# A change to a kernel

A Trainium2 kernel in raw Bass. Each change is traced through the code before it is run; then its result is given, and at the end why.

## The inputs

From the reference program:

~~~python
kernel_name = 'mk_decoder_preln_d1_seqx_r8_1c11e7'
~~~

The reference program's inputs, by name, type and shape:

~~~text
x: float32 [16, 256, 128]
ctx_1024: float32 [16, 1601, 128]
L0_attn_Wqkv: float32 [8, 24]
L0_attn_bqkv: float32 [24]
L0_attn_Wr: float32 [128, 128]
L0_attn_br: float32 [128]
L0_xattn_W: float32 [128, 128]
L0_xattn_b: float32 [128]
L0_ffn_gate_w: float32 [8, 128]
L0_ffn_gate_bias: float32 [8]
L0_ffn_w1: float32 [8, 256, 128]
L0_ffn_w2: float32 [8, 128, 256]
L0_ffn_w3: float32 [8, 256, 128]
L0_ffn_sw1: float32 [256, 128]
L0_ffn_sw2: float32 [128, 256]
L0_ffn_sw3: float32 [256, 128]
~~~

## The kernel

This version passes the check below. Parts that the changes do not touch are left out, as marked.

~~~python
from contextlib import ExitStack
import numpy as np
import concourse.bass as bass
from concourse import mybir
ALU = mybir.AluOpType
ACT = mybir.ActivationFunctionType
AX = mybir.AxisListType
F32 = mybir.dt.float32
F32R = mybir.dt.float32r
BF16 = mybir.dt.bfloat16
U32 = mybir.dt.uint32
P = 128
B, S, D = 16, 256, 128
T = S // P
NT = B * T
H = 16
HE = D // H
HA = 2
HG = H // HA
NG = 4
M = 1601
MB = M // P
MR = M - MB * P
MF = MB * P
NB = MB + 1
H0 = 7 * P
MF3 = H0 + 512
TAIL = M - MF3
HW = (H0, M - H0)
E = 8
INTER = 256
NE = E + 1
WS = NE * 2 * INTER // B
EPS = 1e-5
SCALE = float(1.0 / np.sqrt(np.float32(HE)))
NEG = -1.0e30
TERMS_Q = ((0, 3), (0, 2), (0, 1))
QROWS = 48
KROWS = 51
C_ID, C_MASK, C_U, C_ONE, C_CNT, C_BV, C_BR, C_BIAS, C_GB, C_IOTA, C_END = 0, 128, 256, 384, 512, 544, 672, 800, 804, 812, 820
def decoder_kernel(nc, x, ctx, ctxT, consts, wq, wk, wv, wr, wx, gate, w13, w2, out):
    with ExitStack() as stack:
        def sb(name, shape, dt=F32):
            return stack.enter_context(nc.sbuf_tensor(name, shape, dt))
        def sem(name):
            return stack.enter_context(nc.semaphore(name))
        ps = stack.enter_context(nc.psum_tensor("banks", [P, 8, 512], F32))
        dq = nc.dram_tensor("stack_parts", [2, HA, 3, P // HA, S], BF16).ap()
        dm = nc.dram_tensor("max_parts", [3, H, S], BF16).ap()
        cst = sb("cst", [P, C_END])
        ident_bf = sb("ident_bf", [P, P], BF16)
        mask_bf = sb("mask_bf", [P, NG, P], BF16)
        half = sb("half", [P, 2 * T])
        wq_sb, wk_sb, wv_sb = sb("wq_sb", [P, P]), sb("wk_sb", [P, P]), sb("wv_sb", [P, P])
        wr_sb, wx_sb = sb("wr_sb", [P, P]), sb("wx_sb", [P, P])
        gate_sb = sb("gate_sb", [P, E])
        w13_raw = sb("w13_raw", [P, NE, 2 * INTER])
        w13_hi = sb("w13_hi", [P, NE, 2 * INTER], F32R)
        w13_lo = sb("w13_lo", [P, NE, 2 * INTER], F32R)
        w2_sb = sb("w2_sb", [P, NE, INTER // P, D])
        ident = cst[:, C_ID:C_ID + P]
        upper = cst[:, C_U:C_U + P]
        ones = cst[:, C_ONE:C_ONE + P]
        xall = sb("xall", [P, NT, D])
        st = sb("st", [P, T, 6])
        mv = sb("mv", [P, T, 2])
        rstd = sb("rstd", [P, 2, T])
# ... lines 68 to 87 left out
        prob = [sb(f"prob{n}", [P, 3 * 512]) for n in range(2)]
# ... lines 89 to 100 left out
        xprob = [sb(f"xprob{n}", [P, 7 * P]) for n in range(2)]
# ... lines 102 to 104 left out
        s = {n: sem(n) for n in (
# ... lines 106 to 116 left out
            "half_done", "w2_in", "w13_hi_done", "w13_lo_done", "xt_sb", "xmin_done", "xdiff_done", "xc_done", "xw_step", "xden_done", "xw_done", "out_done")}
        def apart(eng, name, value):
            eng.wait_ge(s[name], value)
            eng.sem_inc(passed[eng.engine], 1)
        passed = {e.engine: sem(f"passed_{n}") for n, e in (("dve", nc.vector), ("pool", nc.gpsimd), ("sp", nc.sync))}
        def flat(b0, n):
            return ps[:].rearrange("p b n -> p (b n)")[:, b0 * 512:b0 * 512 + n]
        def heads4(c0):
            return [4 * c0 + c for c in range(4)]
        xn3, xn3T = sb("xn3", [P, D]), sb("xn3T", [P, P])
        x3_hi, x3_lo = sb("x3_hi", [P, P], F32R), sb("x3_lo", [P, P], F32R)
        lmax, esum, erec = sb("lmax", [P, 1]), sb("esum", [P, 1]), sb("erec", [P, 1])
        ex, sc, biased, top = sb("ex", [P, E]), sb("sc", [P, E]), sb("biased", [P, E]), sb("top", [P, 8])
        topi, topf, oh = sb("topi", [P, 8], U32), sb("topf", [P, 2]), sb("oh", [P, E])
        comb = sb("comb", [P, NE])
        hs = [sb(f"hs{n}", [P, INTER]) for n in range(2)]
        h = [sb(f"h{n}", [P, INTER]) for n in range(2)]
        hT = [sb(f"hT{n}", [P, INTER]) for n in range(2)]
        for n in ("ln3_stats", "ln3_aggr", "ln3_eps", "ln3_rstd", "xn3_done", "xn3T_ps", "xn3T_sb", "lg_ps", "lmax_done", "ex_done",
                  "rt", "comb_init", "comb_done", "xT_split", "up_ps", "silu_done", "h_done", "hT_ps", "hT_sb", "y_ps", "y_done"):
            s[n] = sem(n)
        def over_tiles(eng, tile):
            tile(0, False)
            with eng.Fori(1, NT) as k:
                tile(k, True)
        def moe_pe(pe):
            pe.wait_ge(s["w13_lo_done"], B)
            pe.wait_ge(s["w2_in"], 16)
            pe.wait_ge(s["x3_done"], 4 * B)
            pe.wait_ge(s["oT_sb"], 2 * B)
            def tile(k, later):
                pe.wait_ge(s["xn3_done"], k + 1)
                if later:
                    pe.wait_ge(s["y_done"], k)
                pe.transpose(ps[:, 0, 0:P], xn3[:], ident).then_inc(s["xn3T_ps"], 1)
                pe.wait_ge(s["xn3T_sb"], k + 1)
                pe.matmul(ps[:, 1, 0:E], lhsT=xn3T[:], rhs=gate_sb[:], start=True, stop=True).then_inc(s["lg_ps"], 1)
                pe.wait_ge(s["xT_split"], 2 * k + 2)
                def up(e):
                    if e >= 2:
                        pe.wait_ge(s["h_done"], NE * k + e - 1)
                        pe.wait_ge(s["silu_done"], NE * k + e - 1)
                    for n, (a, b) in enumerate(((x3_hi, w13_hi), (x3_hi, w13_lo), (x3_lo, w13_hi))):
                        mm = pe.matmul(ps[:, 2 + e % 2, :], lhsT=a[:], rhs=b[:, e, :], start=(n == 0), stop=(n == 2))
                    mm.then_inc(s["up_ps"], 1)
                up(0)
                for e in range(NE):
                    if e + 1 < NE:
                        up(e + 1)
                    pe.wait_ge(s["h_done"], NE * k + e + 1)
                    if e >= 2:
                        pe.wait_ge(s["hT_sb"], NE * k + e - 1)
                    for c in range(2):
                        mm = pe.transpose(ps[:, 4 + e % 2, c * P:(c + 1) * P], h[e % 2][:, c * P:(c + 1) * P], ident)
                    mm.then_inc(s["hT_ps"], 1)
                    pe.wait_ge(s["hT_sb"], NE * k + e + 1)
                    for c in range(2):
                        mm = pe.matmul(ps[:, 6, 0:D], lhsT=hT[e % 2][:, c * P:(c + 1) * P], rhs=w2_sb[:, e, c, :],
                                       start=(e == 0 and c == 0), stop=(e == NE - 1 and c == 1))
                mm.then_inc(s["y_ps"], 1)
            over_tiles(pe, tile)
        def moe_act(act):
            def tile(k, later):
                act.wait_ge(s["xn3T_ps"], k + 1)
                act.copy(xn3T[:], ps[:, 0, 0:P]).then_inc(s["xn3T_sb"], 1)
                act.wait_ge(s["lmax_done"], k + 1)
                act.activation(ex[:], ps[:, 1, 0:E], ACT.Exp, bias=lmax[:], accum_out=esum[:]).then_inc(s["ex_done"], 1)
                for e in range(NE):
                    act.wait_ge(s["up_ps"], NE * k + e + 1)
                    if e >= 2:
                        act.wait_ge(s["h_done"], NE * k + e - 1)
                    act.activation(hs[e % 2][:], ps[:, 2 + e % 2, 0:INTER], ACT.Silu).then_inc(s["silu_done"], 1)
                    act.wait_ge(s["hT_ps"], NE * k + e + 1)
                    act.copy(hT[e % 2][:], ps[:, 4 + e % 2, 0:INTER]).then_inc(s["hT_sb"], 1)
            over_tiles(act, tile)
        def moe_dve(dve):
            dve.memset(comb[:], 1.0).then_inc(s["comb_init"], 1)
            dve.wait_ge(s["comb_init"], 1)
            dve.wait_ge(s["x3_done"], 4 * B)
            def tile(k, later):
                if later:
                    apart(dve, "xn3_done", k)
                dve.bn_stats(st[:, 0, :], xall[:, bass.ds(k, 1), :]).then_inc(s["ln3_stats"], 1)
                apart(dve, "ln3_stats", k + 1)
                dve.bn_aggr(mv[:, 0, :], st[:, 0, :]).then_inc(s["ln3_aggr"], 1)
                dve.wait_ge(s["ln3_rstd"], k + 1)
                dve.tensor_scalar(xn3[:].unsqueeze(1), xall[:, bass.ds(k, 1), :], mv[:, 0, 0:1], rstd[:, 1, 0:1], ALU.subtract, ALU.mult
                                  ).then_inc(s["xn3_done"], 1)
                dve.wait_ge(s["lg_ps"], k + 1)
                dve.tensor_reduce(lmax[:], ps[:, 1, 0:E], AX.X, ALU.max, negate=True).then_inc(s["lmax_done"], 1)
                dve.wait_ge(s["ex_done"], k + 1)
                dve.reciprocal(erec[:], esum[:]).then_inc(s["rt"], 1)
                dve.wait_ge(s["rt"], 8 * k + 1)
                dve.tensor_scalar(sc[:], ex[:], erec[:], None, ALU.mult).then_inc(s["rt"], 1)
                dve.wait_ge(s["rt"], 8 * k + 2)
                dve.tensor_tensor(biased[:], sc[:], cst[:, C_GB:C_GB + E], ALU.add).then_inc(s["rt"], 1)
                apart(dve, "rt", 8 * k + 3)
                dve.max(top[:], biased[:]).then_inc(s["rt"], 1)
                apart(dve, "rt", 8 * k + 4)
                dve.max_index(topi[:], top[:], biased[:]).then_inc(s["rt"], 1)
                dve.wait_ge(s["rt"], 8 * k + 5)
                dve.tensor_copy(topf[:], topi[:, 0:2]).then_inc(s["rt"], 1)
                dve.wait_ge(s["rt"], 8 * k + 6)
                iota = cst[:, C_IOTA:C_IOTA + E]
                dve.tensor_scalar(oh[:], iota, topf[:, 0:1], None, ALU.is_equal).then_inc(s["rt"], 1)
                dve.wait_ge(s["rt"], 8 * k + 7)
                dve.scalar_tensor_tensor(oh[:], iota, topf[:, 1:2], oh[:], ALU.is_equal, ALU.add).then_inc(s["rt"], 1)
                dve.wait_ge(s["rt"], 8 * k + 8)
                if later:
                    dve.wait_ge(s["y_ps"], k)
                dve.tensor_tensor(comb[:, 0:E], oh[:], sc[:], ALU.mult).then_inc(s["comb_done"], 1)
                dve.wait_ge(s["comb_done"], k + 1)
                for e in range(NE):
                    dve.wait_ge(s["silu_done"], NE * k + e + 1)
                    if e >= 2:
                        dve.wait_ge(s["hT_ps"], NE * k + e - 1)
                    dve.scalar_tensor_tensor(h[e % 2][:], ps[:, 2 + e % 2, INTER:2 * INTER], comb[:, e:e + 1], hs[e % 2][:],
                                             ALU.mult, ALU.mult).then_inc(s["h_done"], 1)
                dve.wait_ge(s["y_ps"], k + 1)
                dve.tensor_tensor(xall[:, bass.ds(k, 1), :], ps[:, 6, 0:D].unsqueeze(1), xall[:, bass.ds(k, 1), :], ALU.add
                                  ).then_inc(s["y_done"], 1)
            over_tiles(dve, tile)
        def moe_pool(pool):
            pool.wait_ge(s["x3_done"], 4 * B)
            def tile(k, later):
                apart(pool, "ln3_aggr", k + 1)
                pool.tensor_scalar(rstd[:, 0, 0:1], mv[:, 0, 1:2], EPS, None, ALU.add).then_inc(s["ln3_eps"], 1)
                pool.wait_ge(s["ln3_eps"], k + 1)
                pool.tensor_tensor(rstd[:, 1, 0:1], rstd[:, 0, 0:1], half[:, 0:1], ALU.pow).then_inc(s["ln3_rstd"], 1)
                apart(pool, "xn3T_sb", k + 1)
                if later:
                    apart(pool, "y_ps", k)
                pool.tensor_copy(x3_hi[:], xn3T[:]).then_inc(s["xT_split"], 1)
                pool.wait_ge(s["xT_split"], 2 * k + 1)
                pool.tensor_tensor(x3_lo[:], xn3T[:], x3_hi[:].bitcast(F32), ALU.subtract).then_inc(s["xT_split"], 1)
            over_tiles(pool, tile)
        block = stack.enter_context(nc.Block())
        def batches(step):
            def run(eng):
                step(-1, False, False, True)
                step(0, True, False, True)
                with eng.Fori(1, B - 1) as i:
                    step(i, True, True, True)
                step(B - 1, True, True, False)
                step(B, False, True, False)
            return run
        UNITS = [(t, hf) for t in range(T) for hf in range(2)]
        @block.sync
        def _(sp):
            xt = x.rearrange("b (t p) d -> p (b t) d", p=P)
            sp.dma_start(xall[:, 0:2 * T, :], xt[:, 0:2 * T, :]).then_inc(s["x_first_in"], 16)
            sp.dma_start(cst[:], consts).then_inc(s["consts_in"], 16)
            for dst, src in ((wq_sb, wq), (wk_sb, wk), (wv_sb, wv), (wr_sb, wr), (wx_sb, wx), (gate_sb, gate)):
                sp.dma_start(dst[:], src).then_inc(s["weights_in"], 16)
            sp.dma_start(infoT[:], ctxT[0]).then_inc(s["infoT_in"], 16)
            sp.dma_start(xall[:, 2 * T:NT, :], xt[:, 2 * T:NT, :]).then_inc(s["x_in"], 16)
            sp.dma_start(w13_raw[:], w13.rearrange("e p n -> p e n")).then_inc(s["w13_in"], 16)
            sp.dma_start(w2_sb[:], w2).then_inc(s["w2_in"], 16)
            def step(i, new, old, nxt):
                if new and old:
                    apart(sp, "info_hi_done", 2 * i)
                    apart(sp, "info_lo_done", i)
                    sp.dma_start(infoT[:], ctxT[bass.ds(i, 1)].rearrange("o d m -> (o d) m")).then_inc(s["infoT_in"], 16)
                if new:
                    apart(sp, "msplit_step", 4 * i + 4)
                    sp.dma_start(dm.rearrange("c h t -> h c t"), mparts[:]).then_inc(s["mparts_out"], 16)
                    apart(sp, "mparts_out", 16 * i + 16)
                    for a in range(HA):
                        sp.dma_start(qst[64 * a + QROWS:64 * a + KROWS].rearrange("r g t -> r (g t)"),
                                     dm[:, a * HG:(a + 1) * HG, :].rearrange("c g t -> c (g t)")
                                     ).then_inc(s["mrows_in"], 16)
                if nxt:
                    apart(sp, "split_step", 4 * i + 8)
                    for z in range(2):
                        for a in range(HA):
                            sp.dma_start(dq[z, a].rearrange("c p t -> p c t"), parts[64 * a:64 * a + 64, :, z, :]
                                         ).then_inc(s["parts_out"], 16)
                    apart(sp, "parts_out", 64 * i + 128)
                if new:
                    if old:
                        apart(sp, "xpv_ps", 4 * i)
                    sp.dma_start(info[:, 0:MB, :], ctx[bass.ds(i, 1), 0:MF, :].rearrange("o (m p) d -> p (o m) d", p=P)
                                 ).then_inc(s["info_in"], 16)
                    sp.dma_start(info[0:MR, MB, :], ctx[bass.ds(i, 1), MF:M, :].rearrange("o p d -> (o p) d")
                                 ).then_inc(s["info_in"], 16)
                if nxt:
                    rows = dq.rearrange("z a c (e g) t -> z a (c e) (g t)", e=HE)
                    for a in range(HA):
                        if new:
                            apart(sp, "gamma_ps", 12 * i + 6 * a + 6)
                        r = 64 * a
                        for n in (3, 2, 1):
                            sp.dma_start(qst[r:r + n * HE].rearrange("r g t -> r (g t)"), rows[0, a, 0:n * HE]
                                         ).then_inc(s["stack_in"], 16)
                            for m in range(n):
                                sp.dma_start(kst[r + m * HE:r + (m + 1) * HE].rearrange("r g t -> r (g t)"),
                                             rows[1, a, (3 - n) * HE:(4 - n) * HE]).then_inc(s["stack_in"], 16)
                            r += n * HE
            batches(step)(sp)
            out_tiles = out.rearrange("b (t p) d -> p (b t) d", p=P)
            sp.wait_ge(s["y_done"], NT)
            sp.dma_start(out_tiles, xall[:]).then_inc(s["out_done"], 16)
            sp.wait_ge(s["out_done"], 16)
        @block.tensor
        def _(pe):
            pe.wait_ge(s["consts_in"], 16)
            pe.wait_ge(s["weights_in"], 16 * 6)
            pe.wait_ge(s["const_done"], 3)
            def step(i, new, old, nxt):
                j, f = i - 1, i + 1
                def alpha(u0, u1):
# ... lines 328 to 509 left out
        def _(act):
            act.wait_ge(s["consts_in"], 16)
            def step(i, new, old, nxt):
# ... lines 513 to 534 left out
                def cross_exp(u):
                    t, hf = UNITS[u]
                    act.wait_ge(s["xmax_done"], 4 * j + u + 1)
                    if u >= 2:
                        act.wait_ge(s["xt_ps"], 8 * j + 2 * u - 2)
                    act.activation(xprob[hf][:, 0:HW[hf]], flat(0, HW[hf]), ACT.Exp, bias=xmax[:, u:u + 1],
                                   accum_out=xsum[:, u:u + 1]).then_inc(s["xexp_done"], 1)
# ... lines 542 to 565 left out
                def p_exp(n):
                    for kind in range(3):
                        v = 3 * n + kind
                        act.wait_ge(s["gamma_ps"], 12 * i + v + 1)
                        if kind == 0 and n >= 2:
                            act.wait_ge(s["pv_ps"], NG * i + n - 1)
                        act.activation(prob[n % 2][:, kind * 512:(kind + 1) * 512], ps[:, 5 + v % 2, :], ACT.Exp, scale=SCALE
                                       ).then_inc(s["p_exp"], 1)
                if new:
                    p_exp(0)
                if old:
                    cross_copy(3)
                if new:
# ... lines 579 to 581 left out
                    if old:
                        act.wait_ge(s["xs_ps"], 4 * i)
                    act.copy(info_hi[:], infoT[:, 0:MF3]).then_inc(s["info_hi_done"], 1)
                    act.copy(info_tail[:], infoT[:, MF3:M]).then_inc(s["info_hi_done"], 1)
                    if not old:
                        act.wait_ge(s["w13_in"], 16)
                    w = w13_hi[:].rearrange("p e n -> p (e n)")
                    act.copy(w[:, bass.ds(i * WS, WS)], w13_raw[:].rearrange("p e n -> p (e n)")[:, bass.ds(i * WS, WS)]
# ... lines 590 to 593 left out
        def _(dve):
            dve.wait_ge(s["consts_in"], 16)
            dve.tensor_copy(ident_bf[:], ident).then_inc(s["const_done"], 1)
            dve.tensor_copy(mask_bf[:], cst[:, C_MASK:C_MASK + P].unsqueeze(1).to_broadcast([P, NG, P])).then_inc(s["const_done"], 1)
            dve.memset(vaug[:], 1.0)
            dve.memset(xprob[1][:], 0.0)
            dve.memset(kst[:], 1.0).then_inc(s["const_done"], 1)
            dve.wait_ge(s["const_done"], 3)
            def step(i, new, old, nxt):
                j, f = i - 1, i + 1
                def normalised(b, mvt, r, dst, rs, done):
                    dve.wait_ge(s[rs], b + 1)
                    for t in range(T):
                        dve.tensor_scalar(dst[:, t:t + 1, :], xall[:, bass.ds(2 * b + t, 1), :], mvt[:, t, 0:1], r[:, 1, t:t + 1],
                                          ALU.subtract, ALU.mult).then_inc(s[done], 1)
                def statistics(b, stt, mvt, stats, aggr):
                    for t in range(T):
                        dve.bn_stats(stt[:, t, :], xall[:, bass.ds(2 * b + t, 1), :]).then_inc(s[stats], 1)
                    apart(dve, stats, 2 * b + 2)
                    for t in range(T):
                        dve.bn_aggr(mvt[:, t, :], stt[:, t, :]).then_inc(s[aggr], 1)
# ... lines 615 to 628 left out
                def cross_max(u):
                    t, hf = UNITS[u]
                    dve.wait_ge(s["xs_ps"], 4 * j + u + 1)
                    dve.tensor_reduce(xmax[:, u:u + 1], flat(0, HW[hf]), AX.X, ALU.max, negate=True).then_inc(s["xmax_done"], 1)
                def three_parts(name, count, src, rest, dst):
                    dve.tensor_copy(dst[:, 0], src).then_inc(s[name], 1)
                    dve.wait_ge(s[name], 4 * count + 1)
                    dve.tensor_tensor(rest, src, dst[:, 0], ALU.subtract).then_inc(s[name], 1)
                    dve.wait_ge(s[name], 4 * count + 2)
                    dve.tensor_copy(dst[:, 1], rest).then_inc(s[name], 1)
                    dve.wait_ge(s[name], 4 * count + 3)
                    dve.tensor_tensor(dst[:, 2], rest, dst[:, 1], ALU.subtract).then_inc(s[name], 1)
# ... lines 641 to 729 left out
        def _(pool):
# ... lines 731 to 733 left out
            def inverse_deviation(b, mvt, r, aggr, eps, rs):
                apart(pool, aggr, 2 * b + 2)
                pool.tensor_scalar(r[:, 0, :], mvt[:, :, 1], EPS, None, ALU.add).then_inc(s[eps], 1)
                pool.wait_ge(s[eps], b + 1)
                pool.tensor_tensor(r[:, 1, :], r[:, 0, :], half[:, 0:T], ALU.pow).then_inc(s[rs], 1)
            def step(i, new, old, nxt):
                j, f = i - 1, i + 1
                if nxt:
                    inverse_deviation(f, mv, rstd, "ln1_aggr", "ln1_eps", "ln1_rstd")
                if old:
                    pool.wait_ge(s["rden_done"], j + 1)
                    pool.wait_ge(s["num_done"], j + 1)
                    pool.tensor_tensor(on[:].rearrange("p t (h e) -> p (t h) e", e=HE), num[:].rearrange("p t (h e) -> p (t h) e", e=HE),
                                       rden[:].rearrange("p t h -> p (t h)").unsqueeze(2).to_broadcast([P, T * H, HE]), ALU.mult
                                       ).then_inc(s["on_done"], 1)
                if old:
                    inverse_deviation(j, mv2, rstd2, "ln2_aggr", "ln2_eps", "ln2_rstd")
                if new:
                    pool.tensor_tensor(xb[:], xall[:, bass.ds(2 * i, T), :],
                                       cst[:, C_BR:C_BR + D].unsqueeze(1).to_broadcast([P, T, D]), ALU.add).then_inc(s["xb_done"], 1)
                if new:
                    pool.wait_ge(s["em_done"], i + 1)
                    pool.tensor_tensor(emc[:].rearrange("p t h -> p (t h)"), em[:].rearrange("p t h -> p (t h)"), cst[:, C_CNT:C_CNT + T * H],
                                       ALU.mult).then_inc(s["emc_done"], 1)
                    pool.wait_ge(s["sv_sb"], i + 1)
                    pool.tensor_tensor(emsv[:].rearrange("p t (h e) -> p (t h) e", e=HE), sv[:].rearrange("p t (h e) -> p (t h) e", e=HE),
                                       em[:].rearrange("p t h -> p (t h)").unsqueeze(2).to_broadcast([P, T * H, HE]), ALU.mult
                                       ).then_inc(s["emsv_done"], 1)
                if old:
                    pool.wait_ge(s["xmin_done"], j + 1)
                    n2 = xmax[:].rearrange("p (t f) -> p t f", f=2)
                    pool.tensor_tensor(xdiff[:].rearrange("p (t f) -> p t f", f=2), xmin[:].unsqueeze(2).to_broadcast([P, T, 2]), n2,
                                       ALU.subtract).then_inc(s["xdiff_done"], 1)
                    pool.wait_ge(s["xc_done"], j + 1)
                    pool.tensor_tensor(xcs[:], xc[:], xsum[:], ALU.mult).then_inc(s["xw_step"], 1)
                    pool.wait_ge(s["xw_step"], j + 1)
                    cs = xcs[:].rearrange("p (t f) -> p t f", f=2)
                    pool.tensor_tensor(xden[:], cs[:, :, 0], cs[:, :, 1], ALU.add).then_inc(s["xden_done"], 1)
                    pool.wait_ge(s["xrec_done"], j + 1)
                    pool.tensor_tensor(xw[:].rearrange("p (t f) -> p t f", f=2), xc[:].rearrange("p (t f) -> p t f", f=2),
                                       xrec[:].unsqueeze(2).to_broadcast([P, T, 2]), ALU.mult).then_inc(s["xw_done"], 1)
                if new:
                    for n in range(NG):
                        for kind in range(3):
                            apart(pool, "p_exp", 12 * i + 3 * n + kind + 1)
                            v = prob[n % 2][:, kind * 512:(kind + 1) * 512]
                            if kind < 2:
                                v = v.rearrange("p (c q) -> p c q", c=2)[:, :, 0:P]
                            else:
                                v = v.rearrange("p (c q) -> p c q", c=4)
                            pool.affine_select(out=v, in_=v, compare_op=ALU.is_gt, fill=0.0, base=0,
                                               pattern=[[0, 4 if kind == 2 else 2], [1, P]], channel_multiplier=-1
                                               ).then_inc(s["p_masked"], 1)
                    pool.wait_ge(s["info_hi_done"], 2 * i + 2)
                    pool.tensor_tensor(info_lo[:], infoT[:, 0:MF3], info_hi[:].bitcast(F32), ALU.subtract).then_inc(s["info_lo_done"], 1)
                    pool.wait_ge(s["w13_hi_done"], i + 1)
                    cols = bass.ds(i * WS, WS)
                    pool.tensor_tensor(w13_lo[:].rearrange("p e n -> p (e n)")[:, cols], w13_raw[:].rearrange("p e n -> p (e n)")[:, cols],
                                       w13_hi[:].rearrange("p e n -> p (e n)").bitcast(F32)[:, cols], ALU.subtract
                                       ).then_inc(s["w13_lo_done"], 1)
            batches(step)(pool)
            moe_pool(pool)
def constants(bv, br, bq, bk, bx, gate_bias):
# ... lines 797 to 808 left out
    c[:, C_IOTA:C_IOTA + E] = np.arange(E)
    return c
def kernel(**inputs):
    import concourse.bacc as bacc
    from concourse.bass_utils import run_bass_kernel_spmd
    a = {n: np.asarray(v) for n, v in inputs.items()}
    wqkv, bqkv = a["L0_attn_Wqkv"], a["L0_attn_bqkv"]
    heads = np.arange(H)
    wq, wk, wv = (np.zeros((P, P), np.float32) for _ in range(3))
    for h in heads:
        rows = slice(h * HE, (h + 1) * HE)
        col = (h // HG) * 64 + np.arange(HE) * HG + h % HG
        wq[rows, col] = wqkv[:, 0:HE]
        wk[rows, col] = wqkv[:, HE:2 * HE]
        wv[rows, rows] = wqkv[:, 2 * HE:]
    order = lambda b: np.tile(np.repeat(b, HG), HA)
    consts = constants(np.tile(bqkv[2 * HE:], H), a["L0_attn_br"], order(bqkv[0:HE]), order(bqkv[HE:2 * HE]), a["L0_xattn_b"],
                       a["L0_ffn_gate_bias"])
    w1 = np.concatenate([a["L0_ffn_w1"], a["L0_ffn_sw1"][None]])
    w3 = np.concatenate([a["L0_ffn_w3"], a["L0_ffn_sw3"][None]])
    w2 = np.concatenate([a["L0_ffn_w2"], a["L0_ffn_sw2"][None]])
    arrays = {
        "x": a["x"], "ctx": a["ctx_1024"], "ctxT": a["ctx_1024"].transpose(0, 2, 1), "consts": consts,
        "wq": wq, "wk": wk, "wv": wv, "wr": a["L0_attn_Wr"], "wx": a["L0_xattn_W"].T, "gate": a["L0_ffn_gate_w"].T,
        "w13": np.concatenate([w1, w3], axis=1).transpose(0, 2, 1),
        "w2": w2.reshape(NE, D, INTER // P, P).transpose(3, 0, 2, 1),
    }
    arrays = {f"in_{n}": np.ascontiguousarray(v) for n, v in arrays.items()}
    nc = bacc.Bacc("TRN2", target_bir_lowering=False, num_devices=1)
    args = [nc.dram_tensor(n, v.shape, mybir.dt.from_np(v.dtype), kind="ExternalInput").ap() for n, v in arrays.items()]
    out = nc.dram_tensor("out", (B, S, D), F32, kind="ExternalOutput").ap()
    decoder_kernel(nc, *args, out)
    r = run_bass_kernel_spmd(nc, [arrays], core_ids=[0])
    return r.results[0]["out"]
~~~

## The check

Each version is built for the chip and then run in the instruction-level simulator with its race detector on. The run must end, and the outputs must be finite and agree with the reference within bounds. A version can fail by a data race, a semaphore race, a deadlock, NaN or inf, wrong values, a read of memory that it has not written, or a refusal by the build. The simulator fills memory that was never written with NaN and refuses most reads of bytes that still belong to an earlier tile.

## Change 1, to the kernel above

~~~diff
--- before.py
+++ after.py
@@ -29,12 +29,14 @@
 HW = (H0, M - H0)
 E = 8
 INTER = 256
+GT = 4
+GN = GT * P
+NGR = NT // GT
 NE = E + 1
 WS = NE * 2 * INTER // B
 EPS = 1e-5
 SCALE = float(1.0 / np.sqrt(np.float32(HE)))
 NEG = -1.0e30
-TERMS_Q = ((0, 3), (0, 2), (0, 1))
 QROWS = 48
 KROWS = 51
 C_ID, C_MASK, C_U, C_ONE, C_CNT, C_BV, C_BR, C_BIAS, C_GB, C_IOTA, C_END = 0, 128, 256, 384, 512, 544, 672, 800, 804, 812, 820
@@ -54,7 +56,7 @@
         wq_sb, wk_sb, wv_sb = sb("wq_sb", [P, P]), sb("wk_sb", [P, P]), sb("wv_sb", [P, P])
         wr_sb, wx_sb = sb("wr_sb", [P, P]), sb("wx_sb", [P, P])
         gate_sb = sb("gate_sb", [P, E])
-        w13_raw = sb("w13_raw", [P, NE, 2 * INTER])
+        w13_raw = sb("w13_raw", [P, WS])
         w13_hi = sb("w13_hi", [P, NE, 2 * INTER], F32R)
         w13_lo = sb("w13_lo", [P, NE, 2 * INTER], F32R)
         w2_sb = sb("w2_sb", [P, NE, INTER // P, D])
@@ -121,135 +123,229 @@
         passed = {e.engine: sem(f"passed_{n}") for n, e in (("dve", nc.vector), ("pool", nc.gpsimd), ("sp", nc.sync))}
         def flat(b0, n):
             return ps[:].rearrange("p b n -> p (b n)")[:, b0 * 512:b0 * 512 + n]
-        def heads4(c0):
-            return [4 * c0 + c for c in range(4)]
-        xn3, xn3T = sb("xn3", [P, D]), sb("xn3T", [P, P])
-        x3_hi, x3_lo = sb("x3_hi", [P, P], F32R), sb("x3_lo", [P, P], F32R)
-        lmax, esum, erec = sb("lmax", [P, 1]), sb("esum", [P, 1]), sb("erec", [P, 1])
-        ex, sc, biased, top = sb("ex", [P, E]), sb("sc", [P, E]), sb("biased", [P, E]), sb("top", [P, 8])
-        topi, topf, oh = sb("topi", [P, 8], U32), sb("topf", [P, 2]), sb("oh", [P, E])
-        comb = sb("comb", [P, NE])
-        hs = [sb(f"hs{n}", [P, INTER]) for n in range(2)]
-        h = [sb(f"h{n}", [P, INTER]) for n in range(2)]
-        hT = [sb(f"hT{n}", [P, INTER]) for n in range(2)]
-        for n in ("ln3_stats", "ln3_aggr", "ln3_eps", "ln3_rstd", "xn3_done", "xn3T_ps", "xn3T_sb", "lg_ps", "lmax_done", "ex_done",
-                  "rt", "comb_init", "comb_done", "xT_split", "up_ps", "silu_done", "h_done", "hT_ps", "hT_sb", "y_ps", "y_done"):
+        xn3 = xprob[0][:, 0:GN].rearrange("p (t d) -> p t d", t=GT)
+        xn3T = xprob[1][:, 0:GN]
+        x3_hi, x3_lo = sb("x3_hi", [P, NT * P], F32R), sb("x3_lo", [P, NT * P], F32R)
+        st3, mv3, rstd3 = sb("st3", [P, GT, 6]), sb("mv3", [P, GT, 2]), sb("rstd3", [P, 2, GT])
+        logit, ex, sc, biased, eq, oh1, oh2, comb = (sb(n, [P, NT, E]) for n in
+                                                     ("logit", "ex", "sc", "biased", "eq", "oh1", "oh2", "comb"))
+        lmax, esum, erec, m1, i1, m2, i2 = (sb(n, [P, NT]) for n in ("lmax", "esum", "erec", "m1", "i1", "m2", "i2"))
+        comb_g = sb("comb_g", [P, GT, E])
+        sil = [prob[z][:, 2 * GN:3 * GN] for z in range(2)]
+        h = [[prob[n][:, z * GN:(z + 1) * GN] for z in range(2)] for n in range(2)]
+        for n in ("ln3_stats", "ln3_aggr", "ln3_eps", "ln3_rstd", "xn3_done", "xn3T_ps", "xn3T_sb", "x3_lo_done", "lg_ps", "lg_sb",
+                  "route", "ex_done", "comb_done", "comb_g_done",
+                  "up_ps", "silu_done", "h_done", "y_ps", "shared_done", "acc_done"):
             s[n] = sem(n)
-        def over_tiles(eng, tile):
-            tile(0, False)
-            with eng.Fori(1, NT) as k:
-                tile(k, True)
+        def shared_pass(step):
+            def run(eng):
+                step(-1, False, True, False)
+                step(0, True, True, False)
+                with eng.Fori(1, NGR - 1) as g:
+                    step(g, True, True, True)
+                step(NGR - 1, True, False, True)
+            return run
+        def routed_pass(eng, group):
+            group(0, False)
+            with eng.Fori(1, NGR) as g:
+                group(g, True)
         def moe_pe(pe):
             pe.wait_ge(s["w13_lo_done"], B)
             pe.wait_ge(s["w2_in"], 16)
             pe.wait_ge(s["x3_done"], 4 * B)
+            pe.wait_ge(s["xt_sb"], 8 * B)
             pe.wait_ge(s["oT_sb"], 2 * B)
-            def tile(k, later):
-                pe.wait_ge(s["xn3_done"], k + 1)
-                if later:
-                    pe.wait_ge(s["y_done"], k)
-                pe.transpose(ps[:, 0, 0:P], xn3[:], ident).then_inc(s["xn3T_ps"], 1)
-                pe.wait_ge(s["xn3T_sb"], k + 1)
-                pe.matmul(ps[:, 1, 0:E], lhsT=xn3T[:], rhs=gate_sb[:], start=True, stop=True).then_inc(s["lg_ps"], 1)
-                pe.wait_ge(s["xT_split"], 2 * k + 2)
-                def up(e):
-                    if e >= 2:
-                        pe.wait_ge(s["h_done"], NE * k + e - 1)
-                        pe.wait_ge(s["silu_done"], NE * k + e - 1)
-                    for n, (a, b) in enumerate(((x3_hi, w13_hi), (x3_hi, w13_lo), (x3_lo, w13_hi))):
-                        mm = pe.matmul(ps[:, 2 + e % 2, :], lhsT=a[:], rhs=b[:, e, :], start=(n == 0), stop=(n == 2))
+            pe.wait_ge(s["p_exp"], 12 * B)
+            def up(u, g, e, later):
+                for z in range(2):
+                    if later:
+                        pe.wait_ge(s["h_done"], 2 * u - 1 + z)
+                    for half_w in range(2):
+                        w = slice(half_w * INTER + z * P, half_w * INTER + (z + 1) * P)
+                        for n, (a, b) in enumerate(((w13_hi, x3_hi), (w13_lo, x3_hi), (w13_hi, x3_lo))):
+                            mm = pe.matmul(ps[:, 2 * z + half_w, :], lhsT=a[:, e, w], rhs=b[:, bass.ds(g * GN, GN)],
+                                           start=(n == 0), stop=(n == 2))
                     mm.then_inc(s["up_ps"], 1)
-                up(0)
-                for e in range(NE):
-                    if e + 1 < NE:
-                        up(e + 1)
-                    pe.wait_ge(s["h_done"], NE * k + e + 1)
-                    if e >= 2:
-                        pe.wait_ge(s["hT_sb"], NE * k + e - 1)
-                    for c in range(2):
-                        mm = pe.transpose(ps[:, 4 + e % 2, c * P:(c + 1) * P], h[e % 2][:, c * P:(c + 1) * P], ident)
-                    mm.then_inc(s["hT_ps"], 1)
-                    pe.wait_ge(s["hT_sb"], NE * k + e + 1)
-                    for c in range(2):
-                        mm = pe.matmul(ps[:, 6, 0:D], lhsT=hT[e % 2][:, c * P:(c + 1) * P], rhs=w2_sb[:, e, c, :],
-                                       start=(e == 0 and c == 0), stop=(e == NE - 1 and c == 1))
+            def down(u, e, n):
+                pe.wait_ge(s["h_done"], 2 * u + 2)
+                for t in range(GT):
+                    for z in range(2):
+                        mm = pe.matmul(ps[:, 6 + n, t * D:(t + 1) * D], lhsT=h[n][z][:, t * P:(t + 1) * P], rhs=w2_sb[:, e, z, :],
+                                       start=(z == 0), stop=(z == 1))
                 mm.then_inc(s["y_ps"], 1)
-            over_tiles(pe, tile)
+            def step(g, new, nxt, later):
+                f = g + 1
+                if new:
+                    pe.wait_ge(s["x3_lo_done"], g + 1)
+                    up(g, g, E, later)
+                if nxt:
+                    pe.wait_ge(s["xn3_done"], GT * f + GT)
+                    if new:
+                        pe.wait_ge(s["xn3T_sb"], 2 * f)
+                    for t in range(GT):
+                        mm = pe.transpose(ps[:, 4, t * P:(t + 1) * P], xn3[:, t, :], ident)
+                    mm.then_inc(s["xn3T_ps"], 1)
+                if new:
+                    if later:
+                        pe.wait_ge(s["shared_done"], g)
+                    down(g, E, 0)
+                if nxt:
+                    pe.wait_ge(s["xn3T_sb"], 2 * f + 2)
+                    if new:
+                        pe.wait_ge(s["lg_sb"], f)
+                    for t in range(GT):
+                        mm = pe.matmul(ps[:, 5, t * E:(t + 1) * E], lhsT=xn3T[:, t * P:(t + 1) * P], rhs=gate_sb[:],
+                                       start=True, stop=True)
+                    mm.then_inc(s["lg_ps"], 1)
+            shared_pass(step)(pe)
+            def group(g, later):
+                for e in range(E):
+                    r = E * g + e
+                    up(NGR + r, g, e, True)
+                    if e == 0 and later or e >= 3:
+                        pe.wait_ge(s["acc_done"], GT * (r - 2))
+                    elif later:
+                        pe.wait_ge(s["acc_done"], GT * (r - 2))
+                    elif e == 1:
+                        pe.wait_ge(s["shared_done"], NGR)
+                    if e or later:
+                        down(NGR + r - 1, (e - 1) % E, (e - 1) % 2)
+            routed_pass(pe, group)
+            pe.wait_ge(s["acc_done"], GT * (E * NGR - 2))
+            down(NGR + E * NGR - 1, E - 1, 1)
         def moe_act(act):
-            def tile(k, later):
-                act.wait_ge(s["xn3T_ps"], k + 1)
-                act.copy(xn3T[:], ps[:, 0, 0:P]).then_inc(s["xn3T_sb"], 1)
-                act.wait_ge(s["lmax_done"], k + 1)
-                act.activation(ex[:], ps[:, 1, 0:E], ACT.Exp, bias=lmax[:], accum_out=esum[:]).then_inc(s["ex_done"], 1)
-                for e in range(NE):
-                    act.wait_ge(s["up_ps"], NE * k + e + 1)
-                    if e >= 2:
-                        act.wait_ge(s["h_done"], NE * k + e - 1)
-                    act.activation(hs[e % 2][:], ps[:, 2 + e % 2, 0:INTER], ACT.Silu).then_inc(s["silu_done"], 1)
-                    act.wait_ge(s["hT_ps"], NE * k + e + 1)
-                    act.copy(hT[e % 2][:], ps[:, 4 + e % 2, 0:INTER]).then_inc(s["hT_sb"], 1)
-            over_tiles(act, tile)
+            def silu(u, later):
+                for z in range(2):
+                    act.wait_ge(s["up_ps"], 2 * u + z + 1)
+                    if later:
+                        act.wait_ge(s["h_done"], 2 * u - 1 + z)
+                    act.activation(sil[z], ps[:, 2 * z, :], ACT.Silu).then_inc(s["silu_done"], 1)
+            def step(g, new, nxt, later):
+                f = g + 1
+                if new:
+                    silu(g, later)
+                if nxt:
+                    act.wait_ge(s["xn3T_ps"], f + 1)
+                    if new:
+                        act.wait_ge(s["lg_ps"], f)
+                        act.wait_ge(s["x3_lo_done"], f)
+                    act.copy(xn3T, ps[:, 4, :]).then_inc(s["xn3T_sb"], 1)
+                    act.copy(x3_hi[:, bass.ds(f * GN, GN)], ps[:, 4, :]).then_inc(s["xn3T_sb"], 1)
+            act.wait_ge(s["pv_ps"], NG * B)
+            act.wait_ge(s["xt_ps"], 8 * B)
+            shared_pass(step)(act)
+            act.wait_ge(s["route"], 2)
+            act.activation(ex[:], biased[:], ACT.Exp).then_inc(s["ex_done"], 1)
+            def group(g, later):
+                for e in range(E):
+                    silu(NGR + E * g + e, True)
+            routed_pass(act, group)
         def moe_dve(dve):
-            dve.memset(comb[:], 1.0).then_inc(s["comb_init"], 1)
-            dve.wait_ge(s["comb_init"], 1)
-            dve.wait_ge(s["x3_done"], 4 * B)
-            def tile(k, later):
-                if later:
-                    apart(dve, "xn3_done", k)
-                dve.bn_stats(st[:, 0, :], xall[:, bass.ds(k, 1), :]).then_inc(s["ln3_stats"], 1)
-                apart(dve, "ln3_stats", k + 1)
-                dve.bn_aggr(mv[:, 0, :], st[:, 0, :]).then_inc(s["ln3_aggr"], 1)
-                dve.wait_ge(s["ln3_rstd"], k + 1)
-                dve.tensor_scalar(xn3[:].unsqueeze(1), xall[:, bass.ds(k, 1), :], mv[:, 0, 0:1], rstd[:, 1, 0:1], ALU.subtract, ALU.mult
-                                  ).then_inc(s["xn3_done"], 1)
-                dve.wait_ge(s["lg_ps"], k + 1)
-                dve.tensor_reduce(lmax[:], ps[:, 1, 0:E], AX.X, ALU.max, negate=True).then_inc(s["lmax_done"], 1)
-                dve.wait_ge(s["ex_done"], k + 1)
-                dve.reciprocal(erec[:], esum[:]).then_inc(s["rt"], 1)
-                dve.wait_ge(s["rt"], 8 * k + 1)
-                dve.tensor_scalar(sc[:], ex[:], erec[:], None, ALU.mult).then_inc(s["rt"], 1)
-                dve.wait_ge(s["rt"], 8 * k + 2)
-                dve.tensor_tensor(biased[:], sc[:], cst[:, C_GB:C_GB + E], ALU.add).then_inc(s["rt"], 1)
-                apart(dve, "rt", 8 * k + 3)
-                dve.max(top[:], biased[:]).then_inc(s["rt"], 1)
-                apart(dve, "rt", 8 * k + 4)
-                dve.max_index(topi[:], top[:], biased[:]).then_inc(s["rt"], 1)
-                dve.wait_ge(s["rt"], 8 * k + 5)
-                dve.tensor_copy(topf[:], topi[:, 0:2]).then_inc(s["rt"], 1)
-                dve.wait_ge(s["rt"], 8 * k + 6)
-                iota = cst[:, C_IOTA:C_IOTA + E]
-                dve.tensor_scalar(oh[:], iota, topf[:, 0:1], None, ALU.is_equal).then_inc(s["rt"], 1)
-                dve.wait_ge(s["rt"], 8 * k + 7)
-                dve.scalar_tensor_tensor(oh[:], iota, topf[:, 1:2], oh[:], ALU.is_equal, ALU.add).then_inc(s["rt"], 1)
-                dve.wait_ge(s["rt"], 8 * k + 8)
-                if later:
-                    dve.wait_ge(s["y_ps"], k)
-                dve.tensor_tensor(comb[:, 0:E], oh[:], sc[:], ALU.mult).then_inc(s["comb_done"], 1)
-                dve.wait_ge(s["comb_done"], k + 1)
-                for e in range(NE):
-                    dve.wait_ge(s["silu_done"], NE * k + e + 1)
-                    if e >= 2:
-                        dve.wait_ge(s["hT_ps"], NE * k + e - 1)
-                    dve.scalar_tensor_tensor(h[e % 2][:], ps[:, 2 + e % 2, INTER:2 * INTER], comb[:, e:e + 1], hs[e % 2][:],
-                                             ALU.mult, ALU.mult).then_inc(s["h_done"], 1)
-                dve.wait_ge(s["y_ps"], k + 1)
-                dve.tensor_tensor(xall[:, bass.ds(k, 1), :], ps[:, 6, 0:D].unsqueeze(1), xall[:, bass.ds(k, 1), :], ALU.add
-                                  ).then_inc(s["y_done"], 1)
-            over_tiles(dve, tile)
+            dve.wait_ge(s["xt_ps"], 8 * B)
+            apart(dve, "x3_done", 4 * B)
+            def hidden(u, n, read):
+                if read is not None:
+                    dve.wait_ge(s["y_ps"], read)
+                for z in range(2):
+                    dve.wait_ge(s["silu_done"], 2 * u + z + 1)
+                    dve.tensor_tensor(h[n][z], ps[:, 2 * z + 1, :], sil[z], ALU.mult).then_inc(s["h_done"], 1)
+            def step(g, new, nxt, later):
+                f = g + 1
+                if new:
+                    hidden(g, 0, g if later else None)
+                if nxt:
+                    if new:
+                        apart(dve, "xn3_done", GT * f)
+                    for t in range(GT):
+                        dve.bn_stats(st3[:, t, :], xall[:, bass.ds(GT * f + t, 1), :]).then_inc(s["ln3_stats"], 1)
+                    apart(dve, "ln3_stats", GT * f + GT)
+                    for t in range(GT):
+                        dve.bn_aggr(mv3[:, t, :], st3[:, t, :]).then_inc(s["ln3_aggr"], 1)
+                if new:
+                    dve.wait_ge(s["y_ps"], g + 1)
+                    xg = xall[:, bass.ds(GT * g, GT), :]
+                    dve.tensor_tensor(xg, ps[:, 6, :].rearrange("p (t d) -> p t d", t=GT), xg, ALU.add).then_inc(s["shared_done"], 1)
+                if nxt:
+                    dve.wait_ge(s["ln3_rstd"], f + 1)
+                    if new:
+                        dve.wait_ge(s["xn3T_ps"], f)
+                    for t in range(GT):
+                        dve.tensor_scalar(xn3[:, t:t + 1, :], xall[:, bass.ds(GT * f + t, 1), :], mv3[:, t, 0:1], rstd3[:, 1, t:t + 1],
+                                          ALU.subtract, ALU.mult).then_inc(s["xn3_done"], 1)
+                    dve.wait_ge(s["lg_ps"], f + 1)
+                    dve.tensor_copy(logit[:, bass.ds(GT * f, GT), :], ps[:, 5, 0:GT * E].rearrange("p (t e) -> p t e", t=GT)
+                                    ).then_inc(s["lg_sb"], 1)
+            shared_pass(step)(dve)
+            count = iter(range(1, 100))
+            def route(ins):
+                ins.then_inc(s["route"], 1)
+                dve.wait_ge(s["route"], next(count))
+            def wide(v):
+                return v[:].unsqueeze(2).to_broadcast([P, NT, E])
+            def by_expert(c0):
+                return cst[:, c0:c0 + E].unsqueeze(1).to_broadcast([P, NT, E])
+            dve.wait_ge(s["lg_sb"], NGR)
+            route(dve.tensor_reduce(lmax[:], logit[:], AX.X, ALU.max))
+            dve.tensor_tensor(biased[:], logit[:], wide(lmax), ALU.subtract).then_inc(s["route"], 1)
+            next(count)
+            dve.wait_ge(s["ex_done"], 1)
+            route(dve.tensor_reduce(esum[:], ex[:], AX.X, ALU.add))
+            route(dve.reciprocal(erec[:], esum[:]))
+            route(dve.tensor_tensor(sc[:], ex[:], wide(erec), ALU.mult))
+            route(dve.tensor_tensor(biased[:], sc[:], by_expert(C_GB), ALU.add))
+            for m, ind, oh in ((m1, i1, oh1), (m2, i2, oh2)):
+                route(dve.tensor_reduce(m[:], biased[:], AX.X, ALU.max))
+                route(dve.tensor_tensor(eq[:], biased[:], wide(m), ALU.is_equal))
+                route(dve.tensor_tensor(eq[:], eq[:], by_expert(C_IOTA), ALU.mult))
+                route(dve.tensor_reduce(ind[:], eq[:], AX.X, ALU.max))
+                route(dve.tensor_tensor(oh[:], by_expert(C_IOTA), wide(ind), ALU.is_equal))
+                if oh is oh1:
+                    route(dve.scalar_tensor_tensor(biased[:], oh1[:], NEG, biased[:], ALU.mult, ALU.add))
+            route(dve.tensor_tensor(oh2[:], oh1[:], oh2[:], ALU.add))
+            dve.tensor_tensor(comb[:], oh2[:], sc[:], ALU.mult).then_inc(s["comb_done"], 1)
+            def add(g, e):
+                r = E * g + e
+                dve.wait_ge(s["y_ps"], NGR + r + 1)
+                for t in range(GT):
+                    xt = xall[:, bass.ds(GT * g + t, 1), :]
+                    dve.scalar_tensor_tensor(xt, ps[:, 6 + e % 2, t * D:(t + 1) * D].unsqueeze(1), comb_g[:, t, e:e + 1], xt,
+                                             ALU.mult, ALU.add).then_inc(s["acc_done"], 1)
+            def group(g, later):
+                for e in range(E):
+                    r = E * g + e
+                    first = not later and e == 0
+                    hidden(NGR + r, e % 2, NGR if first else NGR + r - 1)
+                    if e:
+                        if e >= 2:
+                            dve.wait_ge(s["acc_done"], GT * (r - 1))
+                        else:
+                            dve.wait_ge(s["comb_g_done"], g + 1)
+                        add(g, e - 1)
+                    elif later:
+                        dve.wait_ge(s["acc_done"], GT * (r - 1))
+                        add(g - 1, E - 1)
+                    if e == 0:
+                        if later:
+                            dve.wait_ge(s["acc_done"], GT * r)
+                        else:
+                            dve.wait_ge(s["comb_done"], 1)
+                        dve.tensor_copy(comb_g[:], comb[:, bass.ds(GT * g, GT), :]).then_inc(s["comb_g_done"], 1)
+            routed_pass(dve, group)
+            dve.wait_ge(s["acc_done"], GT * (E * NGR - 1))
+            add(NGR - 1, E - 1)
         def moe_pool(pool):
-            pool.wait_ge(s["x3_done"], 4 * B)
-            def tile(k, later):
-                apart(pool, "ln3_aggr", k + 1)
-                pool.tensor_scalar(rstd[:, 0, 0:1], mv[:, 0, 1:2], EPS, None, ALU.add).then_inc(s["ln3_eps"], 1)
-                pool.wait_ge(s["ln3_eps"], k + 1)
-                pool.tensor_tensor(rstd[:, 1, 0:1], rstd[:, 0, 0:1], half[:, 0:1], ALU.pow).then_inc(s["ln3_rstd"], 1)
-                apart(pool, "xn3T_sb", k + 1)
-                if later:
-                    apart(pool, "y_ps", k)
-                pool.tensor_copy(x3_hi[:], xn3T[:]).then_inc(s["xT_split"], 1)
-                pool.wait_ge(s["xT_split"], 2 * k + 1)
-                pool.tensor_tensor(x3_lo[:], xn3T[:], x3_hi[:].bitcast(F32), ALU.subtract).then_inc(s["xT_split"], 1)
-            over_tiles(pool, tile)
+            def step(g, new, nxt, later):
+                f = g + 1
+                if nxt:
+                    apart(pool, "ln3_aggr", GT * f + GT)
+                    pool.tensor_scalar(rstd3[:, 0, :], mv3[:, :, 1], EPS, None, ALU.add).then_inc(s["ln3_eps"], 1)
+                    pool.wait_ge(s["ln3_eps"], f + 1)
+                    pool.tensor_tensor(rstd3[:, 1, :], rstd3[:, 0, :], half[:], ALU.pow).then_inc(s["ln3_rstd"], 1)
+                    pool.wait_ge(s["xn3T_sb"], 2 * f + 2)
+                    cols = bass.ds(f * GN, GN)
+                    pool.tensor_tensor(x3_lo[:, cols], xn3T, x3_hi[:].bitcast(F32)[:, cols], ALU.subtract
+                                       ).then_inc(s["x3_lo_done"], 1)
+            shared_pass(step)(pool)
         block = stack.enter_context(nc.Block())
         def batches(step):
             def run(eng):
@@ -270,7 +366,6 @@
                 sp.dma_start(dst[:], src).then_inc(s["weights_in"], 16)
             sp.dma_start(infoT[:], ctxT[0]).then_inc(s["infoT_in"], 16)
             sp.dma_start(xall[:, 2 * T:NT, :], xt[:, 2 * T:NT, :]).then_inc(s["x_in"], 16)
-            sp.dma_start(w13_raw[:], w13.rearrange("e p n -> p e n")).then_inc(s["w13_in"], 16)
             sp.dma_start(w2_sb[:], w2).then_inc(s["w2_in"], 16)
             def step(i, new, old, nxt):
                 if new and old:
@@ -278,6 +373,9 @@
                     apart(sp, "info_lo_done", i)
                     sp.dma_start(infoT[:], ctxT[bass.ds(i, 1)].rearrange("o d m -> (o d) m")).then_inc(s["infoT_in"], 16)
                 if new:
+                    if old:
+                        apart(sp, "w13_lo_done", i)
+                    sp.dma_start(w13_raw[:], w13[bass.ds(i, 1)].rearrange("o p n -> (o p) n")).then_inc(s["w13_in"], 16)
                     apart(sp, "msplit_step", 4 * i + 4)
                     sp.dma_start(dm.rearrange("c h t -> h c t"), mparts[:]).then_inc(s["mparts_out"], 16)
                     apart(sp, "mparts_out", 16 * i + 16)
@@ -314,9 +412,10 @@
                             r += n * HE
             batches(step)(sp)
             out_tiles = out.rearrange("b (t p) d -> p (b t) d", p=P)
-            sp.wait_ge(s["y_done"], NT)
-            sp.dma_start(out_tiles, xall[:]).then_inc(s["out_done"], 16)
-            sp.wait_ge(s["out_done"], 16)
+            with sp.Fori(0, NGR) as g:
+                apart(sp, "acc_done", GT * E * g + GT * E)
+                sp.dma_start(out_tiles[:, bass.ds(GT * g, GT), :], xall[:, bass.ds(GT * g, GT), :]).then_inc(s["out_done"], 16)
+            sp.wait_ge(s["out_done"], 16 * NGR)
         @block.tensor
         def _(pe):
             pe.wait_ge(s["consts_in"], 16)
@@ -583,10 +682,9 @@
                         act.wait_ge(s["xs_ps"], 4 * i)
                     act.copy(info_hi[:], infoT[:, 0:MF3]).then_inc(s["info_hi_done"], 1)
                     act.copy(info_tail[:], infoT[:, MF3:M]).then_inc(s["info_hi_done"], 1)
-                    if not old:
-                        act.wait_ge(s["w13_in"], 16)
+                    act.wait_ge(s["w13_in"], 16 * i + 16)
                     w = w13_hi[:].rearrange("p e n -> p (e n)")
-                    act.copy(w[:, bass.ds(i * WS, WS)], w13_raw[:].rearrange("p e n -> p (e n)")[:, bass.ds(i * WS, WS)]
+                    act.copy(w[:, bass.ds(i * WS, WS)], w13_raw[:]
                              ).then_inc(s["w13_hi_done"], 1)
             batches(step)(act)
             moe_act(act)
@@ -788,7 +886,7 @@
                     pool.tensor_tensor(info_lo[:], infoT[:, 0:MF3], info_hi[:].bitcast(F32), ALU.subtract).then_inc(s["info_lo_done"], 1)
                     pool.wait_ge(s["w13_hi_done"], i + 1)
                     cols = bass.ds(i * WS, WS)
-                    pool.tensor_tensor(w13_lo[:].rearrange("p e n -> p (e n)")[:, cols], w13_raw[:].rearrange("p e n -> p (e n)")[:, cols],
+                    pool.tensor_tensor(w13_lo[:].rearrange("p e n -> p (e n)")[:, cols], w13_raw[:],
                                        w13_hi[:].rearrange("p e n -> p (e n)").bitcast(F32)[:, cols], ALU.subtract
                                        ).then_inc(s["w13_lo_done"], 1)
             batches(step)(pool)
@@ -806,7 +904,7 @@
     c[:, C_BR:C_BR + D] = br
     c[:, C_BIAS], c[:, C_BIAS + 1], c[:, C_BIAS + 2] = bq, bk, bx
     c[:, C_GB:C_GB + E] = gate_bias
-    c[:, C_IOTA:C_IOTA + E] = np.arange(E)
+    c[:, C_IOTA:C_IOTA + E] = E - np.arange(E)
     return c
 def kernel(**inputs):
     import concourse.bacc as bacc
@@ -830,7 +928,7 @@
     arrays = {
         "x": a["x"], "ctx": a["ctx_1024"], "ctxT": a["ctx_1024"].transpose(0, 2, 1), "consts": consts,
         "wq": wq, "wk": wk, "wv": wv, "wr": a["L0_attn_Wr"], "wx": a["L0_xattn_W"].T, "gate": a["L0_ffn_gate_w"].T,
-        "w13": np.concatenate([w1, w3], axis=1).transpose(0, 2, 1),
+        "w13": np.concatenate([w1, w3], axis=1).reshape(B, WS, P).transpose(0, 2, 1),
         "w2": w2.reshape(NE, D, INTER // P, P).transpose(3, 0, 2, 1),
     }
     arrays = {f"in_{n}": np.ascontiguousarray(v) for n, v in arrays.items()}
~~~

### Trace

1. The hunks in order.
   - Constants: GT=4, GN=512, NGR=NT/GT=32/4=8. TERMS_Q is dropped.
   - `w13_raw` shrinks from [P, 9, 512] to [P, WS], with WS = 9*512/16 = 288.
   - The MoE section is rewritten. `xn3`/`xn3T` become views of `xprob[0]`/`xprob[1]`, `sil`/`h` become views of `prob`, and `x3_hi`/`x3_lo` grow to [P, 4096]. There are new st3/mv3/rstd3, routing tiles and semaphores. A shared-expert pass runs over 8 groups, then a routed pass over 8 groups of 8 experts.
   - PE uses banks 0-3 for up, 4 for transposes, 5 for gate logits, and 6 and 7 for down.
   - SP loads w13 one chunk per batch and stores the output per group on `acc_done`.
   - ACT and Pool read `w13_raw[:]`, and ACT waits `w13_in` at 16*i+16.
   - C_IOTA becomes E - arange, and the host w13 array is reshaped.

2. w13 layout. The concatenation is (9, 512, 128). `reshape(B, WS, P)` gives (16, 288, 128) because 9*512 = 4608 = 16*288, and the transpose gives (16, 128, 288). Flat column i*288+c of w13_hi is therefore row e*512+n, as before. The layout agrees.

3. w13_raw reuse. Could the load for batch i overwrite data still being read? SP runs `apart(sp, "w13_lo_done", i)` before loading i. Pool's i-th increment follows `pool.wait_ge(s["w13_hi_done"], i + 1)` of the previous batch, so both readers of the old chunk are done. ACT's wait of 16*i+16 needs the full increment of load i. The earlier load finished before the next was issued, so increments of two loads cannot mix. Closed.

4. Space. w13_raw saves 18432-1152 = 17280 bytes per partition. x3_hi/lo add 2*(16384-512) = 31744. Eight [P, 32, 8] tiles add 8192 and seven [P, 32] tiles add 896, while the removed xn3, xn3T, hs, h and hT free 7168. Net growth is about 16 KiB. The total cannot be formed because declarations are left out.

5. Buffer reuse at MoE entry. ACT waits `pv_ps` at NG*B and `xt_ps` at 8*B before writing xn3T and sil. DVE waits `xt_ps` at 8*B before writing xn3. DVE writes h only after `silu_done`, which follows ACT's pv_ps wait. These readers are covered. Which other readers use the banks in the left-out parts (alpha, gamma, values) cannot be settled here. PE waits `xt_sb`, `p_exp`, `x3_done` and `oT_sb`.

6. Shared pass, step(-1), new=False, nxt=True, f=0.
   - DVE: four bn_stats, `ln3_stats` 4, four bn_aggr, `ln3_aggr` 4.
   - Pool: waits 4, writes rstd3, and `ln3_rstd` becomes 1. `half[:]` is [P, 2*T] = [P, 4], which matches GT.
   - DVE: writes xn3 with four tensor_scalar, `xn3_done` = 4, then waits `lg_ps` >= 1.
   - PE: waits xn3_done >= 4, transposes four blocks into bank 4, xn3T_ps = 1.
   - ACT: copies xn3T and x3_hi, xn3T_sb = 2.
   - PE: gate matmuls into bank 5, lg_ps = 1.
   - Pool: writes x3_lo, x3_lo_done = 1.
   - DVE: copies logits, lg_sb = 1.
   
   This trip ends.

7. Shared pass, step(0, True, True, False), g=0, f=1.
   - PE: waits x3_lo_done >= 1 and runs up(0, 0, 8), leaving up_ps = 2.
   - ACT: silu(0) leaves silu_done = 2.
   - DVE: hidden(0) leaves h_done = 2.
   - DVE: `apart(dve, "xn3_done", 4)` passes, and the stats and aggr for f=1 leave ln3_stats = ln3_aggr = 8.
   - Pool: leaves ln3_rstd = 2, then waits xn3T_sb >= 4.
   
   Does PE's next wait depend on something DVE does later? PE's order is `pe.wait_ge(s["xn3_done"], GT * f + GT)`, that is 8, then the transposes, and only after them `down(g, E, 0)`, whose last matmul increments y_ps. DVE's order after bn_aggr is `dve.wait_ge(s["y_ps"], g + 1)`, that is 1, then the add with shared_done. Only after that come the `tensor_scalar` instructions that raise xn3_done from 4 to 8.

8. Testing that cycle for an escape. xn3_done is incremented only by DVE's tensor_scalar in this step function, four per trip, so it is 4 here. y_ps is incremented only in `down`, and no earlier down exists: step(-1) has new=False and calls none. So y_ps is 0. PE is held at xn3_done >= 8 ahead of its down, and DVE is held at y_ps >= 1 ahead of its xn3 writes. Each queue issues in its program order past a wait. The partial reorder that the Trainium skill's TensorE page describes only pulls weight loads ahead, so it lets no down matmul pass a blocked wait. ACT is then held at xn3T_ps >= 2 and Pool at xn3T_sb >= 4, so neither can free the others. Nothing in the step depends on timing, so the stall occurs on every schedule.

9. Middle and last trips. In a middle trip g, PE would want xn3_done 4g+8 while DVE would want y_ps g+1 first, which is the same cycle. In the last trip nxt is False, so the cycle is absent, but it is never reached.

10. Routed pass, briefly. up(NGR+r) waits h_done 2(8+r)-1+z, the release from the previous unit. down of r-1 into bank 6+(e-1)%2 needs adds through r-3, which is acc_done 4*(r-2). hidden(r) needs down of r-2, which is y_ps 8+r-1. DVE's add of r-1 follows hidden(r), and PE's down of r-1 follows up(r), so no cycle lies there. `comb_g` is rewritten only after acc_done 4*r. These close.

11. Routing and output, briefly. IOTA is 8 - index, so max over eq*IOTA picks the lowest tied index, and `by_expert(C_IOTA)` equal to that value gives the one-hot. The output loop waits 32*(g+1), which is 4 tiles times 8 experts per group. Both are consistent.

12. Weighing. The w13 streaming, buffer views and routed pass hold as far as the printed lines show; the space total and left-out bank users remain open. The fault in steps 7 and 8 is certain on every schedule: PE waits for the next group's normalised tiles before the down matmuls, while DVE waits for those matmuls before writing the tiles. The forecast is a hang in the first full step of the shared pass.

Verdict before the run: it deadlocks (chance of passing: 3 in 100).

### Result

The version deadlocked.

~~~text
DeadlockException: Deadlock detected!
simulate(): machine quiescent with 7 timeline(s) still parked — deadlock:
  Core 0: DVE waits for PE, PE waits for DVE.
  The program has branches, so an instruction said to be still to come may never run.
  Core 0: DVE is stuck at I-2841 (TensorTensor, kernel.py:267): y_ps (Sem208) is 0 and must be >= 1. PE I-1213 (Matmult, kernel.py:173) would add 1, but comes 12 instructions after I-1200, where PE is stuck; 18 more instructions would add to it.
  Core 0: PE is stuck at I-1200 (EventSemaphore, just before kernel.py:186): xn3_done (Sem195) is 4 and must be >= 8. DVE I-2844 (TensorScalarPtr, kernel.py:273) would add 1, but comes 2 instructions after I-2841, where DVE is stuck; 7 more instructions would add to it.
  Core 0: PL is stuck at I-3631 (TensorTensor, kernel.py:346): xn3T_sb (Sem197) is 2 and must be >= 4. ACT I-2150 (TensorCopy, kernel.py:232) would add 1, but comes 1 instruction after I-2149, where ACT is stuck; 3 more instructions would add to it.
  Core 0: SP is stuck at I-248 (EventSemaphore, just before kernel.py:417): acc_done (Sem210) is 0 and must be >= 32. DVE I-3001 (TensorScalarPtr, kernel.py:311) would add 1, but comes 73 instructions after I-2841, where DVE is stuck; 63 more instructions would add to it.
  Core 0: ACT is stuck at I-2149 (EventSemaphore, just before kernel.py:232): xn3T_ps (Sem196) is 1 and must be >= 2. PE I-1204 (Matmult, kernel.py:186) would add 1, but comes 4 instructions after I-1200, where PE is stuck; 1 more instruction would add to it.
~~~

## Trying a fix

Steps 7 and 8 found this fault. PE at I-1200 has xn3_done 4 and needs 8, ahead of the down matmul I-1213. DVE at I-2841 has y_ps 0 and needs 1, ahead of I-2844. The repair lets DVE write xn3 before its y_ps wait, keeping PE's transposes between up and down.

~~~diff
--- before.py
+++ after.py
@@ -262,8 +262,4 @@
                     for t in range(GT):
                         dve.bn_aggr(mv3[:, t, :], st3[:, t, :]).then_inc(s["ln3_aggr"], 1)
-                if new:
-                    dve.wait_ge(s["y_ps"], g + 1)
-                    xg = xall[:, bass.ds(GT * g, GT), :]
-                    dve.tensor_tensor(xg, ps[:, 6, :].rearrange("p (t d) -> p t d", t=GT), xg, ALU.add).then_inc(s["shared_done"], 1)
                 if nxt:
                     dve.wait_ge(s["ln3_rstd"], f + 1)
@@ -273,4 +269,9 @@
                         dve.tensor_scalar(xn3[:, t:t + 1, :], xall[:, bass.ds(GT * f + t, 1), :], mv3[:, t, 0:1], rstd3[:, 1, t:t + 1],
                                           ALU.subtract, ALU.mult).then_inc(s["xn3_done"], 1)
+                if new:
+                    dve.wait_ge(s["y_ps"], g + 1)
+                    xg = xall[:, bass.ds(GT * g, GT), :]
+                    dve.tensor_tensor(xg, ps[:, 6, :].rearrange("p (t d) -> p t d", t=GT), xg, ALU.add).then_inc(s["shared_done"], 1)
+                if nxt:
                     dve.wait_ge(s["lg_ps"], f + 1)
                     dve.tensor_copy(logit[:, bass.ds(GT * f, GT), :], ps[:, 5, 0:GT * E].rearrange("p (t e) -> p t e", t=GT)
~~~

xn3_done reaches 4f+4 without any down matmul, so PE transposes, runs down and raises y_ps for the add. The moved writes touch no tile of group g; the wait on xn3T_ps still guards xn3. No semaphore count or space total changes. The remaining risk is a second fault behind the stall: bank 7 and other buffers shared with left-out attention code, or the routed pass, which has not yet run. Chance of passing: 80 in 100.

The patched version passed the check.

The run confirms that the two waits no longer block each other and that the routed pass runs through in the simulator; the patched version was not run on a chip. The try's words "without any down matmul" hold only for group g's own `down`: from g = 1 on, `hidden(g, 0, g if later else None)` still waits before the xn3 writes for `y_ps` at g, which PE raised in the trip before. The patch cures the fault and keeps the transposes between `up` and `down`. It gives up only the old place of the shared add, which now follows the xn3 writes. PE could be mended instead, with `down(g, E, 0)` before its wait on `xn3_done`.

## Why change 1 failed

An increment placed behind a wait in its engine's program cannot help satisfy what that wait depends on; the code and the message both show it. Before the change no engine in the MoE part looked ahead to the next tile: DVE wrote a tile's `xn3`, PE ran that tile's matmuls, and the next tile's `xn3` came only after the add.

A chip would be harmed too, since the cycle lies in the waits; the TensorE page of the Trainium skill lets only LDWEIGHTS be pulled ahead, and matmuls stay in program order.

The trace in hindsight. The forecast of a hang was right, and by the real cause. Steps 7 and 8 decided it, and they hold.

The sums of step 4 hold on a recount: two tiles of 512 bytes and six of 1024 bytes free 1024 + 6144 = 7168, and -17280 + 31744 + 8192 + 896 - 7168 = 16384 before the small tiles, which is the "about 16 KiB" given there.

Steps 4 and 5 left space and the left-out bank users open; the patched version settles the bank users for the simulator only. Its pass also agrees with steps 10 and 11, whose routed pass and routing the failing version never reached.

To carry over. When a loop is software-pipelined across engines, write each engine's waits and increments for each kind of trip in program order, and check that no engine waits for a signal that is raised only after a wait which depends, directly or through other engines, on that engine's own later instruction.
